# A change to a kernel

A Trainium2 kernel in raw Bass. Each change is traced through the code before it is run; then its result is given, and at the end why.

## The inputs

From the reference program:

~~~python
kernel_name = 'mk_xattn_seq_d2_seqx_r8_81db83'
~~~

The reference program's inputs, by name, type and shape:

~~~text
x: float32 [64, 64, 256]
ctx_2048: float32 [64, 64, 256]
mask_1x1xSxS2_fc1: float32 [1, 1, 64, 64]
mask_Bx1xSxS2_ff1: float32 [64, 1, 64, 64]
L0_xattn_ln1_s: float32 [256]
L0_xattn_ln1_b: float32 [256]
L0_xattn_w_qkv: float32 [256, 768]
L0_xattn_b_qkv: float32 [768]
L0_xattn_w_ao: float32 [256, 256]
L0_xattn_b_ao: float32 [256]
L0_xattn_ln2_s: float32 [256]
L0_xattn_ln2_b: float32 [256]
L0_xattn_w_q: float32 [256, 256]
L0_xattn_b_q: float32 [256]
L0_xattn_w_kv: float32 [256, 512]
L0_xattn_b_kv: float32 [512]
L0_xattn_w_co: float32 [256, 256]
L0_xattn_b_co: float32 [256]
L0_xattn_ln3_s: float32 [256]
L0_xattn_ln3_b: float32 [256]
L0_xattn_w1: float32 [256, 1024]
L0_xattn_b1: float32 [1024]
L0_xattn_w2: float32 [1024, 256]
L0_xattn_b2: float32 [256]
L1_xattn_ln1_w: float32 [256]
L1_xattn_ln1_b: float32 [256]
L1_xattn_ln2_w: float32 [256]
L1_xattn_ln2_b: float32 [256]
L1_xattn_maa_x: float32 [256]
L1_xattn_maa_w1: float32 [256, 160]
L1_xattn_maa_w2: float32 [5, 32, 256]
L1_xattn_maa_stack: float32 [1, 5, 256]
L1_xattn_time_decay: float32 [256]
L1_xattn_td_w1: float32 [256, 64]
L1_xattn_td_w2: float32 [64, 256]
L1_xattn_u: float32 [32, 8, 1]
L1_xattn_Wr: float32 [256, 256]
L1_xattn_Wk: float32 [256, 256]
L1_xattn_Wv: float32 [256, 256]
L1_xattn_Wg: float32 [256, 256]
L1_xattn_Wo: float32 [256, 256]
L1_xattn_gn_w: float32 [256]
L1_xattn_gn_b: float32 [256]
L1_xattn_ffn_maa_k: float32 [256]
L1_xattn_ffn_maa_r: float32 [256]
L1_xattn_Wfk: float32 [256, 256]
L1_xattn_Wfr: float32 [256, 256]
L1_xattn_Wfv: float32 [256, 256]
~~~

## The kernel

This version passes the check below. Parts that the changes do not touch are left out, as marked.

~~~python
import concourse.bass as bass
from concourse import mybir
from contextlib import ExitStack
import numpy as np
FP32 = mybir.dt.float32
ALU = mybir.AluOpType
ACT = mybir.ActivationFunctionType
AX = mybir.AxisListType
B, S, C = 64, 64, 256
P = 128
HALVES = C // P
TILES = B * S // P
# ... lines 13 to 22 stand in the diff
RH, RS = 32, 8
HPH = RH // HALVES
DM, DD, NMIX = 32, 64, 5
COLS = {}
for _name, _n in (("ln1_s", 2), ("ln1_b", 2), ("b_q_self", 2), ("b_k_self", 2), ("b_v_self", 2),
                  ("ln2_s", 2), ("ln2_b", 2), ("b_q_cross", 2), ("b_k_cross", 2), ("b_v_cross", 2),
                  ("ln3_s", 2), ("ln3_b", 2), ("b1", 8), ("r_ln1_w", 2), ("r_ln1_b", 2),
                  ("r_ln2_w", 2), ("r_ln2_b", 2), ("maa_x", 2), ("maa_stack", 2 * NMIX),
                  ("time_decay", 2), ("u", 2), ("gn_w", 2), ("gn_b", 2), ("ffn_maa_k", 2),
                  ("ffn_maa_r", 2)):
    COLS[_name] = (sum(n for _, n in COLS.values()), _n)
NCOLS = sum(n for _, n in COLS.values())
def ds(t, n):
    return bass.ds(t * n, n)
def later(n):
    return not isinstance(n, int) or n > 0
class Core:
    pass
def semaphores(nc, ctx, *names):
    return [ctx.enter_context(nc.semaphore(n)) for n in names]
def col(core, name, i):
    return core.cols[:, COLS[name][0] + i:COLS[name][0] + i + 1]
def load_phase(core, dram):
# ... lines 46 to 61 left out
    core.loads = loads
    core.load_counts = {phase: 16 * len(group) for phase, group in loads.items()}
    with ExitStack() as ctx:
        parts = 4
        [prepared] = semaphores(nc, ctx, "prepared")
        x_loaded = semaphores(nc, ctx, *(f"x_part{i}_loaded" for i in range(parts)))
        block = ctx.enter_context(nc.Block())
        n = TILES // parts
        @block.sync
        def _(sp):
            for i in range(parts):
                cols = slice(i * n * C, (i + 1) * n * C)
                sp.dma_start(core.x[:, cols], dram["x"][:, cols]).then_inc(x_loaded[i], 16)
        @block.scalar
        def _(act):
            for dst, src in loads["self"]:
# ... lines 78 to 94 stand in the diff
                dve.wait_ge(x_loaded[i], 16)
                with dve.Fori(i * n // 4, (i + 1) * n // 4) as r:
                    for j in range(4):
                        nc.vector.bn_stats(core.stats[:, ds(4 * r + j, 6)], core.x[:, ds(4 * r + j, C)])
def load_later(core, sp):
    for phase in ("cross", "gelu", "recurrent"):
        for dst, src in core.loads[phase]:
            sp.dma_start(dst, src).then_inc(core.loaded[phase], 16)
def norm_phase(core, name, phase=None):
    nc = core.nc
    with ExitStack() as ctx:
        step, var_ready, std_ready = semaphores(nc, ctx, f"{name}_step", f"{name}_var_ready", f"{name}_std_ready")
        block = ctx.enter_context(nc.Block())
# ... lines 108 to 110 left out
        if phase:
            @block.sync
            def _(sp):
                sp.wait_ge(core.loaded[phase], core.load_counts[phase])
        @block.vector
        def _(dve):
            nc.vector.tensor_tensor(a, m2_even, m2_odd, ALU.add)
            nc.vector.tensor_tensor(b, mean_even, mean_odd, ALU.subtract)
            nc.vector.tensor_tensor(core.neg_mean[:, :], mean_even, mean_odd, ALU.add).then_inc(step, 1)
            dve.wait_ge(step, 1)
            nc.vector.tensor_tensor(b, b, b, ALU.mult).then_inc(step, 1)
            dve.wait_ge(step, 2)
            nc.vector.tensor_scalar(b, b, 0.25, None, ALU.mult).then_inc(step, 1)
            dve.wait_ge(step, 3)
            nc.vector.scalar_tensor_tensor(out=c, in0=a, scalar=1.0 / C, in1=b, op0=ALU.mult,
                                           op1=ALU.add).then_inc(var_ready, 1)
            dve.wait_ge(std_ready, 1)
            nc.vector.reciprocal(core.rstd[:, :], a).then_inc(step, 1)
# ... lines 129 to 132 left out
        def _(act):
            act.wait_ge(var_ready, 1)
            nc.scalar.activation(a, c, ACT.Sqrt, bias=core.eps[:, :]).then_inc(std_ready, 1)
def attention_phase(core, cross):
    nc = core.nc
    kind = "cross" if cross else "self"
    n = int(cross)
    ln_s, ln_b = ("ln2_s", "ln2_b") if cross else ("ln1_s", "ln1_b")
    wq, q0 = (core.w["w_q"], 0) if cross else (core.w["w_qkv"], 0)
    wk, k0 = (core.w["w_kv"], 0) if cross else (core.w["w_qkv"], C)
    wv, v0 = (core.w["w_kv"], C) if cross else (core.w["w_qkv"], 2 * C)
    wo = core.w["w_co"] if cross else core.w["w_ao"]
    with ExitStack() as ctx:
# ... lines 146 to 330 stand in the diff
                if later(t):
# ... lines 332 to 476 stand in the diff
                dve.wait_ge(proj_ready, t + 1)
                dve.wait_ge(bias_added, t + 1)
# ... lines 479 to 503 stand in the diff
    runs, hidden = TILES // n4, F1 // P
    w1, w2 = core.w["w1"], core.w["w2"]
    with ExitStack() as ctx:
        def sb(name, shape):
            return ctx.enter_context(nc.sbuf_tensor(f"gelu_{name}", shape, FP32))
        xn = sb("xn", [P, n4, C])
        lnT = sb("lnT", [P, HALVES, n4 * P])
        hT = sb("hT", [P, hidden, n4 * P])
        tr = core.banks[0:2]
        up_banks = core.banks[2:5]
        down_banks = core.banks[5:7]
        names = ("xn_ready", "xnT_ready", "ln_ready", "up_ready", "gelu_ready", "down_ready", "x_ready", "bias_added")
        (xn_ready, xnT_ready, ln_ready, up_ready, gelu_ready, down_ready, x_ready,
         bias_added) = semaphores(nc, ctx, *(f"gelu_{s}" for s in names))
        block = ctx.enter_context(nc.Block())
        @block.gpsimd
        def _(pool):
            with pool.Fori(0, runs) as s:
                pool.wait_ge(xn_ready, s + 1)
                xs = core.x[:, ds(s, n4 * C)].rearrange("p (j c) -> p j c", j=n4)
                nc.gpsimd.tensor_tensor(xs, xs, core.rows[:, 2, :].unsqueeze(1).to_broadcast([P, n4, C]),
                                        ALU.add).then_inc(bias_added, 1)
        @block.tensor
        def _(pe):
            def transpose(s):
                pe.wait_ge(xn_ready, s + 1)
                if later(s):
                    pe.wait_ge(ln_ready, s)
                for half in range(HALVES):
                    for j in range(n4):
                        last = nc.tensor.transpose(tr[half][:, j * P:(j + 1) * P],
                                                   xn[:, j, half * P:(half + 1) * P], core.ident[:, :])
                last.then_inc(xnT_ready, 1)
            def up(s):
                pe.wait_ge(ln_ready, s + 1)
# ... lines 539 to 545 left out
            def down(s):
                pe.wait_ge(gelu_ready, s * hidden + hidden)
                if later(s):
                    pe.wait_ge(x_ready, s * n4)
# ... lines 550 to 567 left out
        def _(act):
            def copy_in(s):
                act.wait_ge(xnT_ready, s + 1)
                for half in range(HALVES):
                    last = nc.scalar.activation(lnT[:, half, :], tr[half], ACT.Identity,
                                                scale=col(core, "ln3_s", half), bias=col(core, "ln3_b", half))
                last.then_inc(ln_ready, 1)
            def gelus(s):
                if later(s):
                    act.wait_ge(down_ready, 2 * s)
                for h in range(hidden):
                    act.wait_ge(up_ready, s * hidden + h + 1)
                    nc.scalar.activation(hT[:, h, :], up_banks[h % len(up_banks)], ACT.Gelu_apprx_tanh,
                                         bias=col(core, "b1", h)).then_inc(gelu_ready, 1)
# ... lines 582 to 589 left out
        def _(dve):
            def normalise(s):
                if later(s):
                    dve.wait_ge(xnT_ready, s)
                for j in range(n4):
                    t = s * n4 + j
                    last = nc.vector.tensor_scalar(xn[:, j, :], core.x[:, ds(t, C)], core.rstd[:, ds(t, 1)],
                                                   core.neg_mean[:, ds(t, 1)], ALU.mult, ALU.add)
                last.then_inc(xn_ready, 1)
            def add_residual(s):
# ... lines 600 to 620 left out
NW, NK, NR, NV, NG = range(NMIX)
CH = 2
RT = CH * P
RB = RT // S
# ... lines 625 to 633 left out
def recurrence_phase(core):
    nc = core.nc
    w = core.w
    with ExitStack() as ctx:
        def sb(name, shape):
            return ctx.enter_context(nc.sbuf_tensor(f"rec_{name}", shape, FP32))
        xn = sb("xn", [P, CH, C])
# ... lines 641 to 650 left out
        kT = sb("kT", [P, 2, HALVES, RB, S])
# ... lines 652 to 661 left out
        tr, small = core.banks[0], core.banks[1]
# ... lines 663 to 684 left out
        def _(pool):
# ... lines 686 to 708 left out
            def read(s, u, n):
                pool.wait_ge(scanned, s * GROUPS_R + n + 1)
                half, _ = group(n)
# ... lines 712 to 714 left out
            def body(s, u, more, _):
                if more:
                    step_back(s + 1)
                make_bonus(s, u)
                for n in range(GROUPS_R):
                    if n * JG // JQ == POOL_SUM:
                        read(s, u, n)
                    if n in (2, 3, 4, 5, 6) and more:
                        mix(s + 1, n - 2)
# ... lines 724 to 729 left out
            def transpose(s):
                pe.wait_ge(xn_ready, s + 1)
                if later(s):
                    pe.wait_ge(decay_expd, s)
                for half in range(HALVES):
                    for c in range(CH):
                        a = half * RT + c * P
                        last = nc.tensor.transpose(tr[:, a:a + P], xn[:, c, half * P:(half + 1) * P], core.ident[:, :])
                last.then_inc(xnT_ready, 1)
# ... lines 739 to 888 left out
            def normalise(s):
                if later(s):
                    act.wait_ge(xnT_ready, s)
                for c in range(CH):
                    t = s * CH + c
                    last = nc.scalar.activation(xn[:, c, :], core.x[:, ds(t, C)], ACT.Identity,
                                                scale=core.rstd[:, ds(t, 1)], bias=core.neg_mean[:, ds(t, 1)])
                last.then_inc(xn_ready, 1)
# ... lines 897 to 1092 left out
def gate_phase(core):
    nc = core.nc
    with ExitStack() as ctx:
        def sb(name, shape):
            return ctx.enter_context(nc.sbuf_tensor(f"gate_{name}", shape, FP32))
        rstd = sb("rstd", [P, TILES * RH])
        on = sb("on", [P, 2, CH * C])
        onT = sb("onT", [P, 2, HALVES * RT])
        yT = sb("yT", [P, 2, HALVES * RT])
        tr, proj = core.banks[0:2], core.banks[2:4]
        (std_ready, rstd_ready, on_ready, onT_ready, onT_copied, y_ready, proj_ready, x_ready) = semaphores(
            nc, ctx, *(f"gate_{s}" for s in ("std_ready", "rstd_ready", "on_ready", "onT_ready", "onT_copied",
                                             "y_ready", "proj_ready", "x_ready")))
# ... lines 1106 to 1139 left out
            def body(s, u):
                if run_there(s + 2):
                    transpose(s + 2, u)
                project(s, u)
# ... lines 1144 to 1172 left out
            def add_residual(s, u):
                dve.wait_ge(proj_ready, s + 1)
                xs = core.x[:, ds(s, CH * C)]
                nc.vector.tensor_tensor(xs, proj[u], xs, ALU.add).then_inc(x_ready, 1)
# ... lines 1177 to 1181 left out
            def body(s, u):
                if later(s):
                    add_residual(s - 1, 1 - u)
                if run_there(s + 1):
                    gate(s + 1, 1 - u)
                if run_there(s + 4):
                    invert(s + 4)
                if later(s):
                    make_stats(s - 1)
# ... lines 1191 to 1197 left out
def channel_phase(core, out):
    nc = core.nc
    w = core.w
    with ExitStack() as ctx:
        def sb(name, shape):
            return ctx.enter_context(nc.sbuf_tensor(f"ch_{name}", shape, FP32))
        xn = sb("xn", [P, 2, CH, C])
# ... lines 1205 to 1208 left out
        kk = sb("kk", [P, 2, HALVES * RT])
        rr = sb("rr", [P, 2, CH * C])
        tr, key, recept, value = (core.banks[2 * i:2 * i + 2] for i in range(4))
# ... lines 1212 to 1217 left out
        def _(sp):
# ... lines 1219 to 1223 left out
        def _(pool):
# ... lines 1225 to 1233 left out
        def _(pe):
# ... lines 1235 to 1244 left out
            def keys(s, u):
# ... lines 1246 to 1262 left out
            def values(s, u):
# ... lines 1264 to 1272 left out
            def body(s, u):
                if run_there(s + 2):
                    transpose(s + 2, u)
                if run_there(s + 1):
                    keys(s + 1, 1 - u)
                values(s, u)
                if run_there(s + 1):
                    receptances(s + 1, 1 - u)
# ... lines 1281 to 1286 left out
        def _(act):
            def copy_in(s, u):
# ... lines 1289 to 1291 left out
                for half in range(HALVES):
                    last = nc.scalar.activation(xc[:, u, half, :, 1:S + 1],
                                                tr[u][:, half * RT:(half + 1) * RT].rearrange("p (b t) -> p b t", t=S),
                                                ACT.Identity, scale=col(core, "r_ln2_w", half),
                                                bias=col(core, "r_ln2_b", half))
                last.then_inc(xc_ready, 1)
            def nonlinear(s, u):
# ... lines 1299 to 1303 left out
                if later(s - 1):
                    act.wait_ge(out_ready, s - 1)
                nc.scalar.activation(rr[:, u, :], recept[u], ACT.Sigmoid).then_inc(rr_ready, 1)
            def body(s, u):
                if run_there(s + 2):
                    copy_in(s + 2, u)
                if run_there(s + 1):
                    nonlinear(s + 1, 1 - u)
# ... lines 1312 to 1316 left out
        def _(dve):
            def normalise(s, u):
                if later(s - 1):
                    dve.wait_ge(xnT_ready, s - 1)
                for c in range(CH):
                    t = s * CH + c
                    last = nc.vector.tensor_scalar(xn[:, u, c, :], core.x[:, ds(t, C)], core.rstd[:, ds(t, 1)],
                                                   core.neg_mean[:, ds(t, 1)], ALU.mult, ALU.add)
                last.then_inc(xn_ready, 1)
            def shift(s, u):
                nc.vector.tensor_copy(xc[:, u, :, :, 0], core.state_rows[:, 0, :, ds(s, RB)]).then_inc(first_slot, 1)
                dve.wait_ge(xc_ready, s + 1)
                dve.wait_ge(first_slot, s + 1)
                nc.vector.tensor_tensor(sx[:, :, :, :].rearrange("p h b t -> p (h b) t"),
                                        xc[:, u, :, :, 0:S].rearrange("p h b t -> p (h b) t"),
                                        xc[:, u, :, :, 1:S + 1].rearrange("p h b t -> p (h b) t"),
                                        ALU.subtract).then_inc(sx_ready, 1)
# ... lines 1334 to 1343 left out
            def finish(s, u):
                dve.wait_ge(value_ready, s + 1)
                dve.wait_ge(rr_ready, s + 1)
                nc.vector.tensor_tensor(rr[:, u, :], value[u], rr[:, u, :], ALU.mult).then_inc(rv_ready, 1)
                dve.wait_ge(rv_ready, s + 1)
                xs = core.x[:, ds(s, CH * C)]
                nc.vector.tensor_tensor(xs, rr[:, u, :], xs, ALU.add).then_inc(out_ready, 1)
            def body(s, u):
                if later(s):
                    finish(s - 1, 1 - u)
                if run_there(s + 2):
                    shift(s + 2, u)
                if run_there(s + 3):
                    normalise(s + 3, 1 - u)
# ... lines 1358 to 1368 left out
def build(nc, dram, out):
    core = Core()
    core.nc, core.dram = nc, dram
    with ExitStack() as ctx:
        def sb(name, shape, scope=ctx):
            return scope.enter_context(nc.sbuf_tensor(name, shape, FP32))
# ... lines 1375 to 1378 left out
        core.weights, core.w = {}, {}
        core.x = sb("x", [P, TILES * C])
        core.cols = sb("cols", [P, NCOLS])
        core.ident = sb("ident", [P, P])
        core.stats = sb("stats", [P, TILES * 6])
        core.norm_tmp = sb("norm_tmp", [P, 3, TILES])
        core.neg_mean = sb("neg_mean", [P, TILES])
        core.rstd = sb("rstd", [P, TILES])
        core.eps = sb("eps", [P, 1])
        core.psum = ctx.enter_context(nc.psum_tensor("psum", [P, 8 * 512], FP32))
        core.banks = [core.psum[:, i * 512:(i + 1) * 512] for i in range(8)]
        core.head_sum = sb("head_sum", [P, HALVES, P])
        core.spread = sb("spread", [P, RS, P])
        core.maa_w2a, core.maa_w2b = sb("maa_w2a", [P, C]), sb("maa_w2b", [P, CH, C])
        core.td_w2 = sb("td_w2", [P, CH, C])
# ... lines 1394 to 1411 stand in the diff
            attention_phase(core, False)
            norm_phase(core, "norm2", "cross")
            attention_phase(core, True)
            norm_phase(core, "norm3", "gelu")
            gelu_phase(core)
        core.o = sb("o", [P, TILES * C])
        core.gate = sb("gate", [P, TILES * C])
        core.var = sb("var", [P, TILES * RH])
# ... lines 1420 to 1424 left out
def lay_out(inputs):
# ... lines 1426 to 1431 left out
    def rows(w):
# ... lines 1433 to 1443 left out
    ctx = a["ctx_2048"]
# ... lines 1445 to 1457 left out
    out["spread"] = np.ascontiguousarray(np.stack(
        [(to_rows[half].T & (p[:, None] // RH == jl)).astype(np.float32) for half in range(HALVES) for jl in range(JQ)],
        axis=1))
# ... lines 1461 to 1473 left out
def kernel(**inputs):
# ... lines 1475 to 1478 left out
    dram = {k: nc.dram_tensor(f"in_{k}", v.shape, mybir.dt.from_np(v.dtype), kind="ExternalInput").ap()
# ... lines 1480 to 1484 left out
~~~

## The check

Each version is built for the chip and then run in the instruction-level simulator with its race detector on. The run must end, and the outputs must be finite and agree with the reference within bounds. A version can fail by a data race, a semaphore race, a deadlock, NaN or inf, wrong values, a read of memory that it has not written, or a refusal by the build. The simulator fills memory that was never written with NaN and refuses most reads of bytes that still belong to an earlier tile.

## Change 1, to the kernel above

~~~diff
--- before.py
+++ after.py
@@ -13,10 +13,6 @@
 BPT = P // S
 NH, HD = 16, 16
 PAIRS = NH // 2
-HALF_PAIRS = PAIRS // HALVES
-UNROLLED = 4
-POOL_GROUPS, ACT_GROUPS = (0, 1, 2), (3,)
-PW = 2 * HD + 2
 F1 = 4 * C
 EPS = 1e-5
 MASKED = 10000.0
@@ -78,17 +74,12 @@
                 act.dma_start(dst, src).then_inc(core.loaded["self"], 16)
         @block.gpsimd
         def _(pool):
-            nc.gpsimd.memset(core.vpad[:, :, :], 0.0).then_inc(prepared, 1)
+            nc.gpsimd.memset(core.values[:, :, :, :, :], 1.0).then_inc(core.ones_set, 1)
             nc.gpsimd.memset(core.eps[:, :], EPS).then_inc(prepared, 1)
-            nc.gpsimd.memset(core.k_heads[:, :, :, :], 0.0).then_inc(prepared, 1)
             nc.gpsimd.memset(core.maa_w2b[:, :, :], 0.0).then_inc(prepared, 1)
             nc.gpsimd.memset(core.td_w2[:, :, :], 0.0).then_inc(prepared, 1)
-            pool.wait_ge(prepared, 5)
-            for e in range(2):
-                for b in range(BPT):
-                    a = b * PW + 2 * HD + e
-                    nc.gpsimd.memset(core.vpad[e * S:(e + 1) * S, :, a:a + 1], 1.0).then_inc(prepared, 1)
-            pool.wait_ge(prepared, 9)
+            pool.wait_ge(prepared, 3)
+            pool.wait_ge(core.ones_set, 1)
         @block.vector
         def _(dve):
             for i in range(parts):
@@ -146,185 +137,205 @@
         def sb(name, shape):
             return ctx.enter_context(nc.sbuf_tensor(f"{kind}_{name}", shape, FP32))
         xn = sb("xn", [P, C])
-        lnT = sb("lnT", [P, HALVES, P])
+        lnT = sb("lnT", [P, 2, HALVES, P])
         qT = sb("qT", [P, HALVES, P])
-        kT = sb("kT", [P, HALVES * BPT, S])
-        k_heads = core.k_heads
-        z = sb("z", [P, NH, S])
-        probs = sb("probs", [P, NH * S])
+        k_heads = sb("k_heads", [P, HALVES, 2, P])
+        values = core.values
+        z = sb("z", [P, 2, HALVES, PAIRS * S])
+        probs = sb("probs", [P, 2, PAIRS, P])
         zT = sb("zT", [P, PAIRS, P])
-        row_max = sb("row_max", [P, NH])
+        row_max = sb("row_max", [P, 2, NH])
         recip = sb("recip", [P, NH])
         heads = sb("heads", [P, C])
         headsT = sb("headsT", [P, HALVES, P])
-        encT = sb("encT", [P, HALVES, P]) if cross else None
+        encT = sb("encT", [P, 2, HALVES, P]) if cross else None
         kvT = encT if cross else lnT
-        tr, qk, vv, proj = (core.banks[i] for i in (0, 1, 2, 7))
-        tr, trh = tr[:, 0:C], tr[:, C:2 * C]
-        scores = core.psum[:, 3 * 512:5 * 512].rearrange("p (h k) -> p h k", k=S)
-        outs = core.psum[:, 3 * 512:5 * 512].rearrange("p (r n) -> p r n", n=P)
-        pT = core.psum[:, 5 * 512:7 * 512]
-        names = ("xn_ready xnT_ready ln_ready qk_ready v_ready q_copied v_copied scores_ready masked biased max_ready "
-                 "shifted probs_ready probsT_ready probsT_copied out_ready recip_ready heads_ready headsT_ready "
-                 "headsT_copied proj_ready x_ready bias_added enc_loaded k_copied k_spread_pool k_spread_act").split()
+        score_banks = core.banks[0:4]
+        scores = core.psum[:, 0:4 * 512].rearrange("p (g n) -> p g n", n=512)
+        proj, tr = core.banks[0], core.banks[1]
+        qh = core.banks[4]
+        out_banks = core.banks[5:7]
+        outs = core.psum[:, 5 * 512:7 * 512].rearrange("p (e n) -> p e n", n=512)[:, :, 0:PAIRS * 32].rearrange(
+            "p e (r d) -> p e r d", d=32)
+        vv, kk = core.banks[7][:, 0:C], core.banks[7][:, C:2 * C]
+        names = ("xn_ready xnT_ready ln_ready q_ready k_ready q_copied k_copied v_ready v_copied scores_ready masked biased "
+                 "max_ready shifted probs_ready probsT_ready probsT_copied out_ready recip_ready heads_ready "
+                 "headsT_ready headsT_copied proj_ready x_ready bias_added enc_loaded").split()
         [prepared] = semaphores(nc, ctx, f"{kind}_prepared")
-        (xn_ready, xnT_ready, ln_ready, qk_ready, v_ready, q_copied, v_copied, scores_ready, masked, biased, max_ready,
-         shifted, probs_ready, probsT_ready, probsT_copied, out_ready, recip_ready, heads_ready, headsT_ready,
-         headsT_copied, proj_ready, x_ready, bias_added, enc_loaded, k_copied, k_spread_pool,
-         k_spread_act) = semaphores(nc, ctx, *(f"{kind}_{s}" for s in names))
+        (xn_ready, xnT_ready, ln_ready, q_ready, k_ready, q_copied, k_copied, v_ready, v_copied, scores_ready, masked, biased,
+         max_ready, shifted, probs_ready, probsT_ready, probsT_copied, out_ready, recip_ready, heads_ready,
+         headsT_ready, headsT_copied, proj_ready, x_ready, bias_added,
+         enc_loaded) = semaphores(nc, ctx, *(f"{kind}_{s}" for s in names))
         block = ctx.enter_context(nc.Block())
         def there(t):
-            return not isinstance(t, int) or t < TILES
+            return not isinstance(t, int) or 0 <= t < TILES
+        def periods(eng, body):
+            for t in range(-5, 3):
+                body(t, t % 4)
+            with eng.Fori(0, (TILES - 8) // 4) as i:
+                for j in range(4):
+                    body(4 * i + (3 + j), (3 + j) % 4)
+            for t in range(TILES - 5, TILES + 1):
+                body(t, t % 4)
         if cross:
             @block.sync
             def _(sp):
-                def load(t):
-                    sp.dma_start(encT[:, :, :], core.dram["enc"][:, :, ds(t, P)]).then_inc(enc_loaded, 16)
-                load(0)
-                with sp.Fori(1, TILES) as t:
-                    sp.wait_ge(v_ready, t)
-                    load(t)
+                def load(t, u):
+                    if later(t - 1):
+                        sp.wait_ge(v_ready, t - 1)
+                    sp.dma_start(encT[:, u % 2, :, :], core.dram["enc"][:, :, ds(t, P)]).then_inc(enc_loaded, 16)
+                load(0, 0)
+                load(1, 1)
+                with sp.Fori(1, TILES // 2) as i:
+                    load(2 * i, 0)
+                    load(2 * i + 1, 1)
         else:
             @block.sync
             def _(sp):
                 load_later(core, sp)
-        def spread_keys(eng, groups):
-            for g in groups:
-                rows = slice(32 * g, 32 * (g + 1))
-                last = eng.tensor_tensor(
-                    k_heads[rows, :, 2 * g:2 * g + 2, :],
-                    kT[rows, :, :].unsqueeze(2).to_broadcast([32, HALVES * BPT, 2, S]),
-                    core.parity[rows, :].unsqueeze(1).unsqueeze(3).to_broadcast([32, HALVES * BPT, 2, S]), ALU.mult)
-            return last
         @block.gpsimd
         def _(pool):
             def add_bias(t):
+                pool.wait_ge(core.loaded["self"], core.load_counts["self"])
                 pool.wait_ge(xn_ready, t + 1)
-                if later(t):
-                    pool.wait_ge(k_spread_pool, t)
+                pool.nop(nofuse=True)
                 xt = core.x[:, ds(t, C)]
                 nc.gpsimd.tensor_tensor(xt, xt, core.rows[:, n, :], ALU.add).then_inc(bias_added, 1)
-            def spread(t):
-                pool.wait_ge(bias_added, t + 1)
-                pool.wait_ge(k_copied, t + 1)
-                spread_keys(nc.gpsimd, POOL_GROUPS).then_inc(k_spread_pool, 1)
-            add_bias(0)
-            spread(0)
-            with pool.Fori(1, TILES) as t:
-                add_bias(t)
-                spread(t)
+            def add_mask(t, u, half):
+                bias = core.cross_bias[:, ds(t, S)] if cross else core.self_bias[:, :]
+                pool.wait_ge(prepared, 2)
+                pool.wait_ge(masked, HALVES * t + half + 1)
+                pool.nop(nofuse=True)
+                zs = z[:, u % 2, half, :].rearrange("p (h k) -> p h k", k=S)
+                nc.gpsimd.tensor_tensor(zs, zs, bias.unsqueeze(1).to_broadcast([P, PAIRS, S]),
+                                        ALU.add).then_inc(biased, 1)
+            def subtract_max(t, u, half):
+                pool.wait_ge(max_ready, HALVES * t + half + 1)
+                zs = z[:, u % 2, half, :].rearrange("p (h k) -> p h k", k=S)
+                peak = row_max[:, u % 2, half * PAIRS:(half + 1) * PAIRS]
+                nc.gpsimd.tensor_tensor(zs, zs, peak.unsqueeze(2).to_broadcast([P, PAIRS, S]),
+                                        ALU.subtract).then_inc(shifted, 1)
+            def body(t, u):
+                if there(t + 5):
+                    add_bias(t + 5)
+                if there(t + 2):
+                    for half in range(HALVES):
+                        add_mask(t + 2, u + 2, half)
+                    for half in range(HALVES):
+                        subtract_max(t + 2, u + 2, half)
+            periods(pool, body)
         @block.tensor
         def _(pe):
-            def transpose_in(t):
-                pe.wait_ge(xn_ready, t + 1)
+            def score(t):
+                pe.wait_ge(q_copied, t + 1)
+                pe.wait_ge(k_copied, t + 1)
                 if later(t):
-                    pe.wait_ge(ln_ready, t)
+                    pe.wait_ge(masked, HALVES * t)
                 if later(t - 3):
-                    pe.wait_ge(headsT_copied, t - 3)
-                for half in range(HALVES):
-                    last = nc.tensor.transpose(tr[:, half * P:(half + 1) * P], xn[:, half * P:(half + 1) * P],
-                                               core.ident[:, :])
-                last.then_inc(xnT_ready, 1)
-            def project_qk(t):
+                    pe.wait_ge(x_ready, t - 3)
+                pe.wait_ge(ln_ready, t + 2 if there(t + 1) else TILES)
+                for half in range(HALVES):
+                    for g in range(4):
+                        rows = slice(32 * g, 32 * (g + 1))
+                        for b in range(BPT):
+                            cols = slice(b * S, (b + 1) * S)
+                            last = nc.tensor.matmul(
+                                score_banks[g][cols, half * P:(half + 1) * P].rearrange("p (e k) -> p e k", e=2),
+                                qT[rows, half, cols], k_heads[rows, half, :, cols], start=True, stop=True)
+                last.then_inc(scores_ready, 1)
+            def transpose_probs(t, u):
+                if later(t):
+                    pe.wait_ge(heads_ready, t)
+                for half in range(HALVES):
+                    pe.wait_ge(probs_ready, HALVES * t + half + 1)
+                    for j in range(4):
+                        last = nc.tensor.transpose(out_banks[half][:, j * P:(j + 1) * P],
+                                                   probs[:, u % 2, half * 4 + j, :], core.ident[:, :])
+                    last.then_inc(probsT_ready, 1)
+            def project_qk(t, u):
                 pe.wait_ge(ln_ready, t + 1)
                 if cross:
                     pe.wait_ge(enc_loaded, 16 * t + 16)
-                for dst, w, c0, src in ((0, wq, q0, lnT), (HALVES, wk, k0, kvT)):
+                if later(t):
+                    pe.wait_ge(v_copied, t)
+                if later(t - 3):
+                    pe.wait_ge(headsT_copied, t - 3)
+                for dst, w, c0, src, done in ((kk, wk, k0, kvT, k_ready), (qh, wq, q0, lnT, q_ready)):
                     for half in range(HALVES):
                         for kb in range(HALVES):
                             last = nc.tensor.matmul(
-                                qk[:, (dst + half) * P:(dst + half + 1) * P],
-                                w[:, kb, c0 + half * P:c0 + (half + 1) * P], src[:, kb, :],
+                                dst[:, half * P:(half + 1) * P],
+                                w[:, kb, c0 + half * P:c0 + (half + 1) * P], src[:, u % 2, kb, :],
                                 start=(kb == 0), stop=(kb == HALVES - 1))
-                last.then_inc(qk_ready, 1)
-            def project_v(t):
-                if later(t):
-                    pe.wait_ge(v_copied, t)
-                for kb in range(HALVES):
-                    last = nc.tensor.matmul(vv[:, 0:C], kvT[:, kb, :], wv[:, kb, v0:v0 + C],
-                                            start=(kb == 0), stop=(kb == HALVES - 1))
-                last.then_inc(v_ready, 1)
-            def score(t):
-                pe.wait_ge(q_copied, t + 1)
-                pe.wait_ge(k_spread_pool, t + 1)
-                pe.wait_ge(k_spread_act, t + 1)
-                if later(t):
-                    pe.wait_ge(masked, t)
-                if later(t - 1):
-                    pe.wait_ge(heads_ready, t - 1)
-                for half in range(HALVES):
-                    for b in range(BPT):
-                        last = nc.tensor.matmul(
-                            scores[b * S:(b + 1) * S, half * PAIRS:(half + 1) * PAIRS, :],
-                            qT[:, half, b * S:(b + 1) * S], k_heads[:, half * BPT + b, :, :], start=True, stop=True)
-                    last.then_inc(scores_ready, 1)
-            def transpose_probs(t):
-                if later(t):
-                    pe.wait_ge(probsT_copied, t)
+                    last.then_inc(done, 1)
+            def attend(t, u):
+                pe.wait_ge(core.ones_set, 1)
+                pe.wait_ge(v_copied, t + 1)
+                pe.wait_ge(probsT_copied, HALVES * (t + 1))
+                pe.nop(nofuse=True)
                 for pair in range(PAIRS):
-                    if pair % HALF_PAIRS == 0:
-                        pe.wait_ge(probs_ready, HALVES * t + pair // HALF_PAIRS + 1)
-                    last = nc.tensor.transpose(pT[:, pair * P:(pair + 1) * P], probs[:, pair * P:(pair + 1) * P],
-                                               core.ident[:, :])
-                last.then_inc(probsT_ready, 1)
-            def attend(t):
-                pe.wait_ge(probsT_copied, t + 1)
-                pe.wait_ge(v_copied, t + 1)
-                if there(t + 1):
-                    pe.wait_ge(masked, t + 2)
-                for pair in range(PAIRS):
-                    for b in range(BPT):
-                        rows = slice(b * S, (b + 1) * S)
-                        last = nc.tensor.matmul(outs[rows, pair, 0:PW], zT[:, pair, rows],
-                                                core.vpad[:, pair, b * PW:(b + 1) * PW], start=True, stop=True)
+                    for e in range(2):
+                        keys = slice(e * S, (e + 1) * S)
+                        for b in range(BPT):
+                            rows = slice(b * S, (b + 1) * S)
+                            last = nc.tensor.matmul(out_banks[e][rows, pair * 32:pair * 32 + HD + 1], zT[keys, pair, rows],
+                                                    values[keys, u, b, pair, :], start=True, stop=True)
                 last.then_inc(out_ready, 1)
-            def transpose_heads(t):
-                pe.wait_ge(heads_ready, t + 1)
-                if later(t):
-                    pe.wait_ge(headsT_copied, t)
-                for half in range(HALVES):
-                    last = nc.tensor.transpose(trh[:, half * P:(half + 1) * P], heads[:, half * P:(half + 1) * P],
-                                               core.ident[:, :])
-                last.then_inc(headsT_ready, 1)
             def project_out(t):
                 pe.wait_ge(headsT_copied, t + 1)
-                if later(t):
+                pe.wait_ge(masked, HALVES * (t + 4) if there(t + 3) else HALVES * TILES)
+                if not there(t + 3):
                     pe.wait_ge(x_ready, t)
                 for kb in range(HALVES):
                     last = nc.tensor.matmul(proj[:, 0:C], headsT[:, kb, :], wo[:, kb, :],
                                             start=(kb == 0), stop=(kb == HALVES - 1))
                 last.then_inc(proj_ready, 1)
-            def body(t):
-                if there(t + 1):
-                    score(t + 1)
+            def transpose_in(t):
+                pe.wait_ge(xn_ready, t + 1)
+                if later(t):
+                    pe.wait_ge(ln_ready, t)
+                if later(t - 1):
+                    pe.wait_ge(masked, HALVES * (t - 1))
+                for half in range(HALVES):
+                    last = nc.tensor.transpose(tr[:, half * P:(half + 1) * P], xn[:, half * P:(half + 1) * P],
+                                               core.ident[:, :])
+                last.then_inc(xnT_ready, 1)
+            def transpose_heads(t):
+                pe.wait_ge(heads_ready, t + 1)
+                pe.wait_ge(q_copied, t + 4 if there(t + 3) else TILES)
+                for half in range(HALVES):
+                    last = nc.tensor.transpose(qh[:, half * P:(half + 1) * P], heads[:, half * P:(half + 1) * P],
+                                               core.ident[:, :])
+                last.then_inc(headsT_ready, 1)
+            def project_v(t, u):
+                pe.wait_ge(k_copied, t + 1)
+                for b in range(BPT):
+                    for kb in range(HALVES):
+                        for e in range(2):
+                            last = nc.tensor.matmul(
+                                vv[e * S:(e + 1) * S, b * P:(b + 1) * P].rearrange("p (r d) -> p r d", d=HD),
+                                kvT[:, u % 2, kb, b * S:(b + 1) * S],
+                                wv[:, kb, v0:v0 + C].rearrange("p (r e d) -> p r e d", e=2, d=HD)[:, :, e, :],
+                                start=(kb == 0), stop=(kb == HALVES - 1))
+                last.then_inc(v_ready, 1)
+            def body(t, u):
                 if there(t + 2):
-                    project_qk(t + 2)
-                attend(t)
-                if later(t):
+                    score(t + 2)
+                if there(t):
+                    transpose_probs(t, u)
+                if there(t + 3):
+                    project_qk(t + 3, u + 3)
+                if there(t):
+                    attend(t, u)
+                if there(t - 1):
                     project_out(t - 1)
+                if there(t + 4):
+                    transpose_in(t + 4)
+                if there(t):
+                    transpose_heads(t)
                 if there(t + 3):
-                    transpose_in(t + 3)
-                if there(t + 2):
-                    project_v(t + 2)
-                if there(t + 1):
-                    transpose_probs(t + 1)
-                transpose_heads(t)
-            transpose_in(0)
-            project_qk(0)
-            project_v(0)
-            transpose_in(1)
-            score(0)
-            project_qk(1)
-            project_v(1)
-            transpose_in(2)
-            transpose_probs(0)
-            body(0)
-            with pe.Fori(0, (TILES - 4) // UNROLLED) as i:
-                for j in range(UNROLLED):
-                    body(UNROLLED * i + 1 + j)
-            for t in range(TILES - 3, TILES):
-                body(t)
-            project_out(TILES - 1)
+                    project_v(t + 3, u + 3)
+            periods(pe, body)
         @block.scalar
         def _(act):
             def normalise(t):
@@ -332,145 +343,105 @@
                     act.wait_ge(xnT_ready, t)
                 nc.scalar.activation(xn[:, :], core.x[:, ds(t, C)], ACT.Identity, scale=core.rstd[:, ds(t, 1)],
                                      bias=core.neg_mean[:, ds(t, 1)]).then_inc(xn_ready, 1)
-            def copy_ln(t):
+            def copy_ln(t, u):
                 act.wait_ge(xnT_ready, t + 1)
-                if later(t):
-                    act.wait_ge(v_ready, t)
-                if later(t - 2):
-                    act.wait_ge(headsT_ready, t - 2)
-                for half in range(HALVES):
-                    last = nc.scalar.activation(lnT[:, half, :], tr[:, half * P:(half + 1) * P], ACT.Identity,
+                if later(t - 1):
+                    act.wait_ge(v_ready, t - 1)
+                for half in range(HALVES):
+                    last = nc.scalar.activation(lnT[:, u % 2, half, :], tr[:, half * P:(half + 1) * P], ACT.Identity,
                                                 scale=col(core, ln_s, half), bias=col(core, ln_b, half))
                 last.then_inc(ln_ready, 1)
-            def copy_qk(t):
-                act.wait_ge(qk_ready, t + 1)
+            def copy_q(t):
+                act.wait_ge(q_ready, t + 1)
                 if later(t):
-                    act.wait_ge(scores_ready, HALVES * t)
-                    act.wait_ge(k_spread_pool, t)
-                for half in range(HALVES):
-                    last = nc.scalar.activation(
-                        kT[:, half * BPT:(half + 1) * BPT, :].rearrange("p b k -> p (b k)"),
-                        qk[:, (HALVES + half) * P:(HALVES + half + 1) * P], ACT.Identity,
-                        bias=col(core, f"b_k_{kind}", half))
-                last.then_inc(k_copied, 1)
-                for half in range(HALVES):
-                    last = nc.scalar.activation(qT[:, half, :], qk[:, half * P:(half + 1) * P], ACT.Identity,
+                    act.wait_ge(scores_ready, t)
+                for half in range(HALVES):
+                    last = nc.scalar.activation(qT[:, half, :], qh[:, half * P:(half + 1) * P], ACT.Identity,
                                                 scale=HD ** -0.5, bias=core.q_bias[:, n, half:half + 1])
                 last.then_inc(q_copied, 1)
-            def spread(t):
-                act.wait_ge(k_copied, t + 1)
-                for g in ACT_GROUPS:
-                    rows = slice(32 * g, 32 * (g + 1))
-                    for e in range(2):
-                        last = nc.scalar.activation(k_heads[rows, :, 2 * g + e, :], kT[rows, :, :], ACT.Copy,
-                                                    scale=core.parity[rows, e:e + 1])
-                last.then_inc(k_spread_act, 1)
-            def copy_values(t):
+            def copy_values(t, u):
                 act.wait_ge(v_ready, t + 1)
+                if later(t - 3):
+                    act.wait_ge(out_ready, t - 3)
+                nc.scalar.activation(values[:, u, :, :, 0:HD].rearrange("p b r d -> p (b r) d"),
+                                     vv.rearrange("p (n d) -> p n d", d=HD), ACT.Copy).then_inc(v_copied, 1)
+            def exps(t, u):
+                if later(t - 1):
+                    act.wait_ge(probsT_ready, HALVES * (t - 1))
+                for half in range(HALVES):
+                    act.wait_ge(shifted, HALVES * t + half + 1)
+                    nc.scalar.activation(probs[:, u % 2, half * 4:(half + 1) * 4, :].rearrange("p r k -> p (r k)"),
+                                         z[:, u % 2, half, :], ACT.Exp).then_inc(probs_ready, 1)
+            def copy_probs(t):
                 if later(t):
                     act.wait_ge(out_ready, t)
-                for e in range(2):
-                    for b in range(BPT):
-                        a = b * PW + e * HD
-                        last = nc.scalar.activation(
-                            core.vpad[e * S:(e + 1) * S, :, a:a + HD],
-                            vv[b * S:(b + 1) * S, 0:C].rearrange("p (r e d) -> p r e d", r=PAIRS, e=2)[:, :, e, :],
-                            ACT.Copy)
-                last.then_inc(v_copied, 1)
-            def exps(t):
-                if later(t):
-                    act.wait_ge(probsT_ready, t)
-                for half in range(HALVES):
-                    act.wait_ge(shifted, HALVES * t + half + 1)
-                    its_heads = slice(half * PAIRS, (half + 1) * PAIRS)
-                    nc.scalar.activation(probs[:, half * PAIRS * S:(half + 1) * PAIRS * S],
-                                         z[:, its_heads, :].rearrange("p h k -> p (h k)"), ACT.Exp).then_inc(probs_ready, 1)
-            def copy_probs(t):
-                act.wait_ge(probsT_ready, t + 1)
-                if later(t):
-                    act.wait_ge(out_ready, t)
-                for j in range(2):
-                    last = nc.scalar.activation(zT[:, j * PAIRS // 2:(j + 1) * PAIRS // 2, :],
-                                                pT[:, j * 512:(j + 1) * 512], ACT.Copy)
-                last.then_inc(probsT_copied, 1)
+                for half in range(HALVES):
+                    act.wait_ge(probsT_ready, HALVES * t + half + 1)
+                    nc.scalar.activation(zT[:, half * 4:(half + 1) * 4, :].rearrange("p r q -> p (r q)"),
+                                         out_banks[half], ACT.Copy).then_inc(probsT_copied, 1)
             def copy_heads(t):
                 act.wait_ge(headsT_ready, t + 1)
                 if later(t):
                     act.wait_ge(proj_ready, t)
                 for half in range(HALVES):
-                    last = nc.scalar.activation(headsT[:, half, :], trh[:, half * P:(half + 1) * P], ACT.Identity,
+                    last = nc.scalar.activation(headsT[:, half, :], qh[:, half * P:(half + 1) * P], ACT.Identity,
                                                 bias=col(core, f"b_v_{kind}", half))
                 last.then_inc(headsT_copied, 1)
-            def body(t):
-                copy_probs(t)
-                if there(t + 2):
-                    copy_ln(t + 2)
-                if later(t):
-                    copy_heads(t - 1)
+            def body(t, u):
+                if there(t):
+                    copy_probs(t)
+                if there(t + 1):
+                    exps(t + 1, u + 1)
                 if there(t + 3):
-                    normalise(t + 3)
-                if there(t + 2):
-                    copy_qk(t + 2)
-                if there(t + 1):
-                    copy_values(t + 1)
-                if there(t + 1):
-                    exps(t + 1)
-                if there(t + 2):
-                    spread(t + 2)
-            normalise(0)
-            copy_ln(0)
-            normalise(1)
-            act.wait_ge(prepared, 1)
-            copy_qk(0)
-            spread(0)
-            copy_values(0)
-            copy_ln(1)
-            normalise(2)
-            copy_qk(1)
-            spread(1)
-            exps(0)
-            body(0)
-            with act.Fori(1, TILES - 3) as t:
-                body(t)
-            for t in range(TILES - 3, TILES):
-                body(t)
-            copy_heads(TILES - 1)
+                    copy_q(t + 3)
+                if there(t + 4):
+                    copy_ln(t + 4, u + 4)
+                if there(t + 5):
+                    normalise(t + 5)
+                if there(t):
+                    copy_heads(t)
+                if there(t + 3):
+                    copy_values(t + 3, (u + 3) % 4)
+            act.wait_ge(prepared, 2)
+            periods(act, body)
         @block.vector
         def _(dve):
-            def apply_mask(t):
+            def apply_mask(t, u):
                 mask = core.cross_mask[:, ds(t, S)] if cross else core.self_mask[:, :]
+                dve.wait_ge(scores_ready, t + 1)
+                if later(t - 1):
+                    dve.wait_ge(probs_ready, HALVES * (t - 1))
+                for half in range(HALVES):
+                    nc.vector.tensor_tensor(
+                        z[:, u % 2, half, :].rearrange("p (g e k) -> p g e k", g=4, e=2),
+                        scores[:, :, half * P:(half + 1) * P].rearrange("p g (e k) -> p g e k", e=2),
+                        mask.unsqueeze(1).unsqueeze(1).to_broadcast([P, 4, 2, S]), ALU.mult).then_inc(masked, 1)
+            def find_max(t, u, half):
+                dve.wait_ge(biased, HALVES * t + half + 1)
+                nc.vector.tensor_reduce(out=row_max[:, u % 2, half * PAIRS:(half + 1) * PAIRS],
+                                        in_=z[:, u % 2, half, :].rearrange("p (h k) -> p h k", k=S),
+                                        op=ALU.max, axis=AX.X).then_inc(max_ready, 1)
+            def pad_keys(t):
+                dve.wait_ge(k_ready, t + 1)
                 if later(t):
-                    dve.wait_ge(probs_ready, HALVES * t)
-                for half in range(HALVES):
-                    dve.wait_ge(scores_ready, HALVES * t + half + 1)
-                    its_heads = slice(half * PAIRS, (half + 1) * PAIRS)
-                    last = nc.vector.tensor_tensor(z[:, its_heads, :], scores[:, its_heads, :],
-                                                   mask.unsqueeze(1).to_broadcast([P, PAIRS, S]), ALU.mult)
-                last.then_inc(masked, 1)
-            def subtract_max(t):
-                bias = core.cross_bias[:, ds(t, S)] if cross else core.self_bias[:, :]
-                dve.wait_ge(masked, t + 1)
-                nc.vector.tensor_tensor(z[:, :, :], z[:, :, :], bias.unsqueeze(1).to_broadcast([P, NH, S]),
-                                        ALU.add).then_inc(biased, 1)
-                dve.wait_ge(biased, t + 1)
-                nc.vector.tensor_reduce(out=row_max[:, :], in_=z[:, :, :], op=ALU.max, axis=AX.X).then_inc(max_ready, 1)
-                dve.wait_ge(max_ready, t + 1)
-                for half in range(HALVES):
-                    its_heads = slice(half * PAIRS, (half + 1) * PAIRS)
-                    nc.vector.tensor_tensor(z[:, its_heads, :], z[:, its_heads, :],
-                                            row_max[:, its_heads].unsqueeze(2).to_broadcast([P, PAIRS, S]),
-                                            ALU.subtract).then_inc(shifted, 1)
+                    dve.wait_ge(scores_ready, t)
+                for half in range(HALVES):
+                    last = nc.vector.scalar_tensor_tensor(
+                        out=k_heads[:, half, :, :],
+                        in0=kk[:, half * P:(half + 1) * P].unsqueeze(1).to_broadcast([P, 2, P]),
+                        scalar=col(core, f"b_k_{kind}", half),
+                        in1=core.parity[:, :].unsqueeze(2).to_broadcast([P, 2, P]), op0=ALU.add, op1=ALU.mult)
+                last.then_inc(k_copied, 1)
             def divide(t):
                 dve.wait_ge(out_ready, t + 1)
-                nc.vector.reciprocal(recip[:, :].rearrange("p (r e) -> p r e", e=2),
-                                     outs[:, :, 2 * HD:PW]).then_inc(recip_ready, 1)
+                nc.vector.reciprocal(recip[:, :].rearrange("p (e r) -> p e r", e=2),
+                                     outs[:, :, :, HD]).then_inc(recip_ready, 1)
                 dve.wait_ge(recip_ready, t + 1)
                 if later(t):
                     dve.wait_ge(headsT_ready, t)
                 nc.vector.tensor_tensor(
-                    heads[:, :].rearrange("p (r e d) -> p r e d", e=2, d=HD),
-                    outs[:, :, 0:2 * HD].rearrange("p r (e d) -> p r e d", e=2),
-                    recip[:, :].rearrange("p (r e) -> p r e", e=2).unsqueeze(3).to_broadcast([P, PAIRS, 2, HD]),
+                    heads[:, :].rearrange("p (r e d) -> p e r d", e=2, d=HD), outs[:, :, :, 0:HD],
+                    recip[:, :].rearrange("p (e r) -> p e r", e=2).unsqueeze(3).to_broadcast([P, 2, PAIRS, HD]),
                     ALU.mult).then_inc(heads_ready, 1)
             def add_residual(t):
                 xt = core.x[:, ds(t, C)]
@@ -479,25 +450,23 @@
                 nc.vector.tensor_tensor(xt, proj[:, 0:C], xt, ALU.add).then_inc(x_ready, 1)
                 dve.wait_ge(x_ready, t + 1)
                 nc.vector.bn_stats(core.stats[:, ds(t, 6)], xt)
-            def body(t):
-                if there(t + 1):
-                    apply_mask(t + 1)
-                    subtract_max(t + 1)
-                divide(t)
-                if later(t):
+            def body(t, u):
+                if there(t + 2):
+                    apply_mask(t + 2, u + 2)
+                    find_max(t + 2, u + 2, 0)
+                if there(t + 3):
+                    pad_keys(t + 3)
+                if there(t + 2):
+                    find_max(t + 2, u + 2, 1)
+                if there(t):
+                    divide(t)
+                if there(t - 1):
                     add_residual(t - 1)
             b_q = COLS[f"b_q_{kind}"][0]
             nc.vector.tensor_scalar_mul(core.q_bias[:, n, :], core.cols[:, b_q:b_q + 2], HD ** -0.5).then_inc(prepared, 1)
             mask, bias = (core.cross_mask, core.cross_bias) if cross else (core.self_mask, core.self_bias)
             nc.vector.tensor_scalar(bias[:, :], mask[:, :], -1.0, MASKED, ALU.add, ALU.mult).then_inc(prepared, 1)
-            dve.wait_ge(prepared, 2)
-            apply_mask(0)
-            subtract_max(0)
-            body(0)
-            with dve.Fori(1, TILES - 1) as t:
-                body(t)
-            body(TILES - 1)
-            add_residual(TILES - 1)
+            periods(dve, body)
 def gelu_phase(core):
     nc = core.nc
     n4 = 4
@@ -1394,18 +1363,18 @@
         core.state_rows = sb("state_rows", [P, 2, HALVES, B])
         core.state0 = sb("state0", [P, HALVES * RS, B])
         weights(SECOND_WEIGHTS, ctx)
+        [core.ones_set] = semaphores(nc, ctx, "ones_set")
         phases = ("self", "cross", "gelu", "recurrent")
         core.loaded = dict(zip(phases, semaphores(nc, ctx, *(f"{phase}_weights_loaded" for phase in phases))))
         with ExitStack() as first:
             core.rows = sb("rows", [P, 3, C], first)
             core.parity = sb("parity", [P, 2], first)
             core.q_bias = sb("q_bias", [P, 2, HALVES], first)
-            core.k_heads = sb("k_heads", [P, HALVES * BPT, PAIRS, S], first)
             core.self_mask = sb("self_mask", [P, S], first)
             core.self_bias = sb("self_bias", [P, S], first)
             core.cross_mask = sb("cross_mask", [P, TILES * S], first)
             core.cross_bias = sb("cross_bias", [P, TILES * S], first)
-            core.vpad = sb("vpad", [P, PAIRS, BPT * PW], first)
+            core.values = sb("values", [P, 4, BPT, PAIRS, HD + 1], first)
             weights(FIRST_WEIGHTS, first)
             load_phase(core, dram)
             norm_phase(core, "norm1", "self")
~~~

### Trace

1. The diff, hunk by hunk.
   - Constants: `HALF_PAIRS`, `UNROLLED`, `POOL_GROUPS`, `ACT_GROUPS` and `PW` go.
   - Load phase: the memsets of `vpad` and `k_heads` go. `core.values` is set to 1.0 with `ones_set`, and `prepared` now reaches 3.
   - Attention set-up: two slots for `lnT`, `z`, `probs`, `row_max` and `encT`, four for `values`. Scores use banks 0-3, `proj` is bank 0, `tr` bank 1, `qh` bank 4, outs and transposed probs banks 5-6, `vv`/`kk` bank 7. `periods` is added.
   - Sync: the `enc` loads run through two slots on one semaphore, `enc_loaded`.
   - Pool takes the mask bias and the max subtraction. PE, ACT and DVE bodies are reordered.
   - Build: `ones_set` and `values` are added; `k_heads` and `vpad` leave.

2. Trips. `TILES` is 32. `periods` runs t = -5..2, then 6 trips of 4 giving 3..26, then 27..32. In the loop t+5 is at most 31 and t-1 at least 2, so `there` returning True for a symbolic t is right. `4 * i + (3 + j)` mod 4 is `(3 + j) % 4`, so slots agree at 2/3 and at 26/27. Every tile is covered once.

3. Are the ones in `values` written before they are read? The memset fills every byte, pool waits `ones_set` 1, and `attend` waits it again. `copy_values` writes only `0:HD`, so column 16 stays 1.0 in both attention phases. Slot reuse: `copy_values(t)` waits `out_ready` t-3, so `attend(t-4)` is done. Four slots suffice.

4. Head layout. Partition 32g+16e+d of half h is head 8h+2g+e, and `z` is `(g e k)`, so pair 4h+g transposes to partitions (e, k). `vv` puts head parity e on partitions 64e.., with columns `(b r d)`, matching `values[keys, u, b, pair, :]`. `divide` maps e, r back to `(r e d)`. The values agree.

5. Banks 0-3. Row group g writes only bank g, which satisfies the Trainium skill's PSUM page: different row tiles may not write one bank together. `score(5)` in body 3 waits `masked` 10, `x_ready` 2 and `ln_ready` 7, covering the mask of tile 4, the residual of tile 1 in bank 0 and `copy_ln(6)` in bank 1. `project_out(2)` waits `masked` 12, so all reads of tile 5's scores are done. `transpose_in(7)` waits `masked` 12 as well. In the tail, `project_out(29)` waits `x_ready` 29 itself. No overlap remains.

6. Bank 4. `project_qk(6)` waits `headsT_copied` 3, and `transpose_heads(3)` waits `q_copied` 7. At t = 29 there is no `project_qk`; does `transpose_heads(29)` overtake `copy_heads(28)`? `project_out(28)`, ahead of it on PE, waits `headsT_copied` 29. That closes it.

7. Banks 5-7. `transpose_probs(t)` waits `heads_ready` t, and `attend(t)` waits `probsT_copied` 2(t+1). ACT copies bank 5 while PE fills bank 6, which are different banks. In bank 7, `project_v` waits `k_copied` t+1 and the next `project_qk` waits `v_copied`. `start` on one column range clears only bits, and earlier groups in the same bank and quadrants are complete.

8. SBUF slots. `copy_ln(t)` waits `v_ready` t-1, freeing tile t-2. `apply_mask(t)` waits `probs_ready` 2(t-1), which also implies the subtraction that read `row_max` of t-2. `exps(t)` waits `probsT_ready` 2(t-1). `qT` and `k_heads` wait `scores_ready` t. `pad_keys` has one PSUM tensor, `kk`, and an SBUF `parity`, which is legal; pool operands are all in SBUF.

9. Is there a cycle? Body 3: PE `score(5)` needs results of body 2 only. ACT `copy_ln(7)` needs `transpose_in(7)`, which needs DVE's `apply_mask(5)`, not pool's work of body 3. Pool's `add_bias(8)` waits `normalise(8)`, then `add_mask(5)` runs, then DVE reaches `divide(3)` and PE `transpose_heads(3)`. `exps(4)` needs `shifted` 10, from pool's body 2. The prologue runs `transpose_in(0)`, `project_qk(0)`, `score(0)` in bodies -4, -3, -2. The chain advances.

10. Cross loads. `load(0, 0)` and `load(1, 1)` both skip the wait, since `later(-1)` and `later(0)` are False. Each does `.then_inc(enc_loaded, 16)`. `project_qk(0)` runs `pe.wait_ge(enc_loaded, 16 * t + 16)`, that is 16. Which increments can meet 16? The Trainium skill's DMA page says a DMA's 16 is made of separate completions from engines that finish independently, and that two DMAs in flight on one semaphore can fill each other's count.
    Part of load 1 with part of load 0 makes 16 while slot 0 is incomplete. PE then reads `encT[:, 0, ...]` that nothing proves landed.

11. Does another line order them? The removed version held `load(t)` behind `v_ready` t, so each earlier load had been consumed. Now `load(2)` waits `v_ready` 1, which shows load 0 was waited for but not load 1. `project_qk(1)` waits 32, which parts of loads 1 and 2 can meet. The pattern lasts to loads 30 and 31. The semaphore is local to the cross phase and no other wait on the loads is printed. By contrast `x_loaded` has one semaphore per part, and the weights are waited for at their full total. The question stays open in the code and is the fault.

12. Space. The attention buffers grow by roughly 11 KiB per partition; 8 KiB of `k_heads` leave, and `values` adds about 2 KiB over `vpad`. The total cannot be formed from the printed lines.

13. Weighing. Banks, slots, layout and progress close. What remains is `enc_loaded`: two unordered DMAs increment one semaphore and an intermediate threshold is waited on. It holds on every schedule as an ambiguous wait; stale `encT` data would be its consequence. The forecast is a semaphore race in the cross attention. The doubt is whether the detector treats same-queue DMAs as ordered, which the Trainium skill does not grant the chip.

Verdict before the run: it fails with a semaphore race (chance of passing: 25 in 100).

### Result

The version failed with a semaphore race.

~~~text
SemaphoreRace: PE (I-3124) waits for semaphore $169 cross_enc_loaded >= 16, which can be met by SP (I-2799) (incremented it to 16) and also by SP (I-2800) (incremented it to 32): on hardware the wait may pass after either.
~~~

## Trying a fix

Steps 10 and 11 found it: $169 `cross_enc_loaded` >= 16, waited for by PE I-3124, is met by SP I-2799 or I-2800, the loads of tiles 0 and 1. A repair can give each `encT` slot its own semaphore, counted by that slot's loads alone.

~~~diff
--- before.py
+++ after.py
@@ -161,10 +161,10 @@
         names = ("xn_ready xnT_ready ln_ready q_ready k_ready q_copied k_copied v_ready v_copied scores_ready masked biased "
                  "max_ready shifted probs_ready probsT_ready probsT_copied out_ready recip_ready heads_ready "
-                 "headsT_ready headsT_copied proj_ready x_ready bias_added enc_loaded").split()
+                 "headsT_ready headsT_copied proj_ready x_ready bias_added enc_loaded0 enc_loaded1").split()
         [prepared] = semaphores(nc, ctx, f"{kind}_prepared")
         (xn_ready, xnT_ready, ln_ready, q_ready, k_ready, q_copied, k_copied, v_ready, v_copied, scores_ready, masked, biased,
          max_ready, shifted, probs_ready, probsT_ready, probsT_copied, out_ready, recip_ready, heads_ready,
          headsT_ready, headsT_copied, proj_ready, x_ready, bias_added,
-         enc_loaded) = semaphores(nc, ctx, *(f"{kind}_{s}" for s in names))
+         *enc_loaded) = semaphores(nc, ctx, *(f"{kind}_{s}" for s in names))
         block = ctx.enter_context(nc.Block())
         def there(t):
@@ -184,5 +184,5 @@
                     if later(t - 1):
                         sp.wait_ge(v_ready, t - 1)
-                    sp.dma_start(encT[:, u % 2, :, :], core.dram["enc"][:, :, ds(t, P)]).then_inc(enc_loaded, 16)
+                    sp.dma_start(encT[:, u % 2, :, :], core.dram["enc"][:, :, ds(t, P)]).then_inc(enc_loaded[u % 2], 16)
                 load(0, 0)
                 load(1, 1)
@@ -256,5 +256,5 @@
                 pe.wait_ge(ln_ready, t + 1)
                 if cross:
-                    pe.wait_ge(enc_loaded, 16 * t + 16)
+                    pe.wait_ge(enc_loaded[u % 2], 8 * t + (16 - 8 * (u % 2)))
                 if later(t):
                     pe.wait_ge(v_copied, t)
~~~

Tiles 0, 2, 4 wait for 16, 32, 48 on one semaphore, and tiles 1, 3, 5 for the same on the other. `load(t)` waits `v_ready` t-1, so its increment follows PE's wait for tile t-2 in that slot. The parity of `u` equals that of `t`, also in the prologue. One more semaphore per phase is needed. A second fault in the cross phase, hidden so far, is the main risk; the odds are good. Chance of passing: 84 in 100.

The patched version passed the check.

The pass confirms that one semaphore per `encT` slot removes the ambiguous wait, and that the count `8 * t + (16 - 8 * (u % 2))` fits both slots through all 32 tiles; the patched version was not run on a chip. The patch cures the fault: two loads may still be in flight, and no wait is added. It costs one more semaphore in each attention phase; the self phase uses neither of its two.

## Why change 1 failed

The rule is from the Trainium skill's DMA page: a DMA's 16 is a sum of separate engine completions, and two DMAs in flight on one semaphore can fill each other's count. Before the change, `sp.wait_ge(v_ready, t)` ahead of each later load kept a second load from starting. The page reports stale data seen on trn2, so a chip could read an incomplete `encT` slot; for this kernel that is not run.

The trace in hindsight. The forecast was right, by the real cause, and steps 10 and 11 decided it. Recounted, 6 trips give 3..26, `score(5)` waits `masked` 10, `x_ready` 2 and `ln_ready` 7, and the attention buffers grow by 11 KiB in the cross phase. The result settles the doubt of step 13: the checker does not take these two DMAs of one queue as ordered. Step 12 rested on left-out totals; the build accepted the version. The pass of the patched version leaves the closings of steps 2 to 9 unchallenged in the simulator, and settles nothing about the chip.

To carry over. When a DMA may start before an earlier one on the same semaphore has landed, as when a single-buffered load becomes double-buffered, check that no consumer waits for a count short of their full total that increments of the later one can help to meet; a buffer-free wait that lags one tile does not order the loads.
